# A change to a kernel

A Trainium2 kernel in raw Bass. Each change is traced through the code before it is run; then its result is given, and at the end why.

## The inputs

From the reference program:

~~~python
kernel_name = 'mk_decoder_preln_d1_seqx_r2_3ebc81'
~~~

The reference program's inputs, by name, type and shape:

~~~text
x: float32 [4, 2048, 512]
ctx_1024: float32 [4, 77, 512]
L0_attn_log_dt: float32 [64]
L0_attn_log_Lambda_real: float32 [64]
L0_attn_Lambda_imag: float32 [64]
L0_attn_V: complex64 [64, 64]
L0_attn_Vinv: complex64 [64, 64]
L0_xattn_Wq: float32 [512, 512]
L0_xattn_Wk: float32 [512, 512]
L0_xattn_Wv: float32 [512, 512]
L0_xattn_Wo: float32 [512, 512]
L0_ffn_W_exp: float32 [512, 2048]
L0_ffn_b_exp: float32 [2048]
L0_ffn_up_weights: float32 [11, 1024, 2, 2]
L0_ffn_up_bias: float32 [2048]
L0_ffn_down_weights: float32 [11, 1024, 2, 2]
L0_ffn_W_con: float32 [2048, 512]
L0_ffn_b_con: float32 [512]
L0_ffn_down_bias: float32 [512]
~~~

## The kernel

This version passes the check below. Parts that the changes do not touch are left out, as marked.

~~~python
import concourse.bass as bass
from concourse import mybir
from contextlib import ExitStack
import math
def decoder_layer(nc, x, ctxT, log_dt, log_re, lam_im, vt, vinv, wqT, wkT, wvT, woT, wexpT, bexp, upbias,
                  lo_up, lo_dn, hi_up, hi_dn, wcon, bcon, dbias, ident_in, out):
    F32, F32R, I32 = mybir.dt.float32, mybir.dt.float32r, mybir.dt.int32
    ALU = mybir.AluOpType
    ACT = mybir.ActivationFunctionType
    AX = mybir.AxisListType
    P = 128
    NB, S, D = x.shape
    HS = vt.shape[0]
    L = ctxT.shape[2] // x.shape[0]
# ... lines 15 to 17 left out
    KC = D // P
    HPC = P // HD
    CK = HPC * L
    LP = L + L % 2
# ... lines 22 to 24 left out
    CKP = 2 * P + KU
    VW = [2 * HD, HPC * HD, HPC * HD]
    V_AT = [0, VW[0], VW[0] + VW[1], sum(VW)]
    assert 2 * L <= P + L and 2 * P < CK <= 2 * P + KB
    MC = HID // P
    LOS = 7
    HIS = 4
    LOW = lo_up.shape[1]
    GT = 512
    LG = P // MC
    XS = 5
    STAGES = 8
    T = GT // P
    NG = NB * S // GT
# ... lines 39 to 48 left out
    x_g = x.rearrange("t (g p) d -> g p t d", p=P)
    x1_d = nc.dram_tensor("x1_scratch", [NB * S, D], F32).ap()
    x2_d = nc.dram_tensor("x2_scratch", [NB * S, D], F32).ap()
    x1_st = x1_d.rearrange("(t g p) d -> g p t d", t=NB, p=P)
# ... lines 53 to 55 left out
    kt_d = nc.dram_tensor("kt_scratch", [2, P, KC, NB * L], F32).ap()
    VT = -(-NB * L // P)
    v_rows = [min(P, NB * L - P * i) for i in range(VT)]
    v_d = nc.dram_tensor("v_scratch", [2, NB * L, D], F32).ap()
# ... lines 60 to 67 left out
    WB, RING, GR = 2, 7, 4
    wup_d = nc.dram_tensor("wup_scratch", [P, UNITS, 2, HW], F32).ap()
    wdn_d = nc.dram_tensor("wdn_scratch", [P, UNITS, 2, HW], F32).ap()
    raw = lambda a: a.bitcast(F32)
    rows = lambda w: w.rearrange("(k p) n -> p k n", p=P)
    base = -(-nc.sbuf_base // 64) * 64
    class Region:
        def __init__(self, at):
            self.at = at
        def put(self, name, shape, dt):
            size = 4 * math.prod(shape[1:])
            t = nc.alloc_sbuf_tensor_at(name, shape, dt, offset=self.at)
            self.at += -(-size // 32) * 32
            return t
# ... lines 82 to 99 left out
    xa = r1.put("xa", [P, XS, T, D], F32)
    wa_at = r1.at
    xu = r1.put("xu", [P, MC, D], F32)
    yg = nc.alloc_sbuf_tensor_at("yg", [P, MC, D], F32, offset=wa_at)
    mq_up_at = r1.at
# ... lines 105 to 111 left out
    rh = r1.put("rh", [P, NB * HS], F32R)
    rl = r1.put("rl", [P, NB * HS], F32R)
    wb_at = r1.at
    xg = r1.put("xg", [P, MC, D], F32)
    yd = nc.alloc_sbuf_tensor_at("yd", [P, MC, D], F32, offset=wb_at)
    wgd_at = r1.at
    wgd = r1.put("wgd", [P, LOW], F32)
    wgu_at = r1.at
    wgu = r1.put("wgu", [P, LOW], F32)
# ... lines 121 to 124 left out
    stage = [nc.alloc_sbuf_tensor_at(f"stage{i}", [P, D], F32, offset=at) for i, at in enumerate(stage_at)]
    paths = [r1.put(n, [P, MC, MC], F32) for n in ("path_up", "path_dn")]
    be = r1.put("be", [P, MC], F32)
    ubs = r1.put("ubs", [P, MC], F32)
    bg = r1.put("bg", [P, MC], F32)
    ubg = r1.put("ubg", [P, MC], F32)
    bits = r1.put("bits", [P, HIS, 2], F32)
    same = r1.put("same", [P, LG], F32)
    sel, tree = [], []
    for m, n in enumerate(("up", "dn")):
# ... lines 135 to 142 stand in the diff
    rs = Region(wb_at)
    wk = rs.put("wk", [P, KC, D], F32)
    wv = rs.put("wv", [P, KC, D], F32)
    vsh = rs.put("vsh", [P, VT, D], F32R)
    vsl = rs.put("vsl", [P, VT, D], F32R)
    assert rs.at <= wgd_at
    half_at = lambda t, i: xt1_at + 4 * KC * GT * (2 * t + i)
    hw = [nc.alloc_sbuf_tensor_at(n, [P, MC, HIS, MC // 2, 2, 2], F32, offset=at) for n, at in (("hw_up", mq_up_at), ("hw_dn", mq_dn_at))]
    rt = Region(half_at(1, 1))
    sm = rt.put("sm", [HS, 32], F32)
    vt_s = rt.put("vt_s", [HS, HS, 2], F32)
    vi_s = rt.put("vi_s", [HS, HS, 2], F32)
    vr, vi, avr, avi, avn, t0, t1 = (rt.put(n, [HS, HS], F32) for n in ("vr", "vi", "avr", "avi", "avn", "t0", "t1"))
    ur2, ui2, un2 = (rt.put(n, [HS, 2, HS], F32) for n in ("ur2", "ui2", "un2"))
    wr2 = [rt.put(f"wr2_{k}", [HS, 2 * HS], F32) for k in range(NB - 1)]
    wi2 = [rt.put(f"wi2_{k}", [HS, 2 * HS], F32) for k in range(NB - 1)]
    assert rt.at <= half_at(1, 1) + 4 * KC * GT
# ... lines 160 to 163 left out
    wq_raw = nc.alloc_sbuf_tensor_at("wq_raw", [P, KC, D], F32, offset=r2.at)
# ... lines 165 to 172 left out
    assert r2.at <= xt1_at
# ... lines 174 to 182 left out
    wo_raw = nc.alloc_sbuf_tensor_at("wo_raw", [P, KC, D], F32, offset=r2.at)
# ... lines 184 to 192 left out
    assert r2.at <= nc.sbuf_usable_end
# ... lines 194 to 196 left out
    assert prep.at <= gap_end
    r3 = Region(free_first)
    X = r3.put("X", [P, 2 * T, D], F32)
# ... lines 200 to 205 left out
    assert len(spots) >= 2 * PROD
    xth, xtl = [], []
    for i, o in enumerate((0, 3, 1, 2, 6, 5, 4)):
        xth.append((o, nc.alloc_sbuf_tensor_at(f"xth{o}", [P, 2, GT], F32R, offset=spots[2 * i])))
        xtl.append((o, nc.alloc_sbuf_tensor_at(f"xtl{o}", [P, 2, GT], F32R, offset=spots[2 * i + 1])))
    xth, xtl = [t for _, t in sorted(xth, key=lambda v: v[0])], [t for _, t in sorted(xtl, key=lambda v: v[0])]
    U = nc.alloc_sbuf_tensor_at("U", [P, 4, GT], F32, offset=after_keep + 4 * T * D)
    before = spots[-1] + 8 * GT
    r3 = Region(before + -(-(free_values - before) // (4 * GT)) * 4 * GT)
    assert r3.at - free_values <= 4 * GT
# ... lines 216 to 225 left out
    ob = nc.alloc_sbuf_tensor_at("ob", [P, D], F32, offset=places.pop(0))
    for at in spots[2 * PROD:]:
        places += [at, at + 4 * GT]
    assert len(places) >= 4 * HC
    G = [[nc.alloc_sbuf_tensor_at(f"G{q}_{c}", [P, GT], F32, offset=places[4 * c + q]) for c in range(HC)] for q in range(4)]
    ob2 = nc.alloc_sbuf_tensor_at("ob2", [P, D], F32, offset=places[4 * HC - 1])
    lo_at = [MC * (2 ** (s + 1) - 2) for s in range(LOS + 1)]
    tup = wgu[:, lo_at[LOS - 1]:lo_at[LOS]]
    tdn = wgd[:, lo_at[LOS - 1]:lo_at[LOS]]
    with ExitStack() as ctx:
        def sem(name):
            return ctx.enter_context(nc.semaphore(name))
        ps = ctx.enter_context(nc.psum_tensor("ps", [P, 8, 512], F32))
        s5_loaded, ident_loaded, kctx_loaded, wv_loaded = (
            sem(n) for n in ("s5_loaded", "ident_loaded", "kctx_loaded", "wv_loaded"))
        lo_loaded = [sem("lo_up_loaded"), sem("lo_dn_loaded")]
        xu_loaded = [sem(f"xu_loaded{q}") for q in range(4)]
        bias_loaded = sem("bias_loaded")
        yg_loaded = [sem(f"yg_loaded{q}") for q in range(4)]
        hw_loaded = [sem("hw_up_loaded"), sem("hw_dn_loaded")]
# ... lines 246 to 248 left out
        s5_act, s5_dve, s5_pe = sem("s5_act"), sem("s5_dve"), sem("s5_pe")
        r_zero, r_hi, r_lo = sem("r_zero"), sem("r_hi"), sem("r_lo")
        kv_pe, kv_hi, kv_lo = sem("kv_pe"), sem("kv_hi"), sem("kv_lo")
        kt_stored, v_stored = sem("kt_stored"), sem("v_stored")
        lo_step, tup_ready, tdn_ready = sem("lo_step"), sem("tup_ready"), sem("tdn_ready")
# ... lines 254 to 256 left out
        x_loaded, x1_stored = [sem(f"x_loaded{i}") for i in range(XS)], sem("x1_stored")
        ln_step, ln_var, ln_pow, ln_ready = sem("ln_step"), sem("ln_var"), sem("ln_pow"), sem("ln_ready")
        half_ready, xn1_ready = sem("half_ready"), sem("xn1_ready")
# ... lines 260 to 351 left out
        for h in range(HPC):
            r = 0
            while r < L:
                c, at = divmod(h * L + r, P)
                n = min(L - r, P - at)
                pieces += [(h, r, n, c, at)] + [(h, r, n, c, at + KB)] * (c == 2)
                r += n
        assert [(h, c) for h, _, _, c, _ in pieces] == [(0, 0), (1, 0), (1, 1), (2, 1), (3, 1), (3, 2), (3, 2)]
        def split3(pe, bank, parts, first=True, last=True, go_on=False):
            n = 3 * len(parts)
            i = 0
            for ah, al, bh, bl in parts:
                for a, b in ((ah, bh), (ah, bl), (al, bh)):
                    mm = pe.matmul(bank, a, b, start=first and i == 0, stop=last and i == n - 1, skip_group_check=go_on)
# ... lines 366 to 374 stand in the diff
        x_turns = lambda g: 16 * (g // XS + 1)
        group_end = lambda g: sum(PER_GROUP[:g + 1])
        def pieces_at(g, c):
            first, m = group_end(g) - PER_GROUP[g], PER_GROUP[g]
# ... lines 379 to 382 left out
        @block.sync
        def _(sp):
            for k, v in enumerate((log_dt, log_re, lam_im)):
# ... lines 386 to 424 stand in the diff
            def load_v(b):
                for hl, t in ((0, vh), (1, vl)):
                    for h, r, n, c, at in pieces:
                        to = V_AT[c] + h * HD
                        src = v_d[hl, b * L + r:b * L + r + n, :].rearrange("k (f n) -> k f n", f=KC)
                        sp.dma_start(raw(t[at:at + n, :, to:to + HD]),
# ... lines 431 to 452 left out
            def bias_rows(n):
# ... lines 454 to 456 left out
                elif n == DL + 3:
                    staged(DL)
                    sp.dma_start(ubs[:, :], b_d[1].rearrange("a (q p) -> p (a q)", p=P), allow_slow_non_contiguous=True).then_inc(ubs_loaded, 16)
            def quarter(g):
                if YG_AT <= g < YG_AT + 4:
                    q = g - YG_AT
                    sp.wait_ge(piece_pe, LU + 4 * q + 4)
                    w = wcon.rearrange("(p j) n -> p j n", j=MC)
                    sp.dma_start(yg[:, 4 * q:4 * q + 4, :], w[:, 4 * q:4 * q + 4, :]).then_inc(yg_loaded[q], 16)
# ... lines 466 to 471 stand in the diff
                    q = g - YD_AT
                    staged(BL)
                    sp.wait_ge(piece_pe, UH + 4 * q + 4)
                    by_chunk = wh_d.rearrange("(c p) n -> p c n", p=P)
                    sp.dma_start(yd[:, 4 * q:4 * q + 4, :], by_chunk[:, 4 * q:4 * q + 4, :]).then_inc(yd_loaded[q], 16)
            for g in range(NG):
                for c in range(KC):
# ... lines 479 to 484 stand in the diff
                        if g and g + 4 < NG:
                            load_x(g + 4)
                        quarter(g)
# ... lines 488 to 492 left out
                sp.dma_start(x1_st[g], xa[:, xslot(g), :, :]).then_inc(x1_stored, 16)
# ... lines 494 to 523 left out
            def store_wc(n):
# ... lines 525 to 529 left out
                sp.dma_start(to[:, :, 0], raw(wc_h[:, :, :])).then_inc(wc_stored, 16)
# ... lines 531 to 536 left out
            for g in range(2, NG - 2):
# ... lines 538 to 541 left out
                if b and g % GB == 0:
                    if b < NB - 1:
# ... lines 544 to 549 left out
            def load_ring(n):
                p, b = divmod(n, UNITS)
# ... lines 552 to 554 left out
                sp.dma_start(raw(ring[:, n % RING]), d[:, WB * b:WB * (b + 1)]).then_inc(w_loaded[n % RING], 16)
# ... lines 556 to 605 left out
        def _(pool):
# ... lines 607 to 609 left out
            def low_paths(w, up, loaded, ready, stages=range(1, LOS)):
                pool.wait_ge(loaded, 16)
                for s in stages:
                    n = 2 ** s
                    old, new = w[:, lo_at[s - 1]:lo_at[s]], w[:, lo_at[s]:lo_at[s + 1]]
                    if up:
                        new = new.rearrange("p (c o l) -> p c o l", o=2, l=n)
                        old = old.rearrange("p (c l) -> p c l", l=n).unsqueeze(2).broadcast_to([P, MC, 2, n])
                    else:
                        new = new.rearrange("p (h o) -> p h o", o=2)
                        old = old.unsqueeze(2).broadcast_to([P, MC * n, 2])
                    ins = nc.gpsimd.tensor_tensor(new, new, old, ALU.mult)
                    if s < LOS - 1:
# ... lines 623 to 629 stand in the diff
                pool.wait_ge(half_ready, 1)
                pool.wait_ge(ln_var, n + 1)
                nc.gpsimd.tensor_tensor(rstd[:, :], var_e[:, :], mhalf[:, :], ALU.pow).then_inc(ln_pow, 1)
# ... lines 633 to 640 stand in the diff
                eye = same[:, :].unsqueeze(1).broadcast_to([P, MC * MC, LG])
                nc.gpsimd.tensor_tensor(out, path, eye, ALU.mult).then_inc(mq_ready, 1)
            picks = Link(pool, pool_sel)
# ... lines 644 to 650 left out
            def pick_bit(m, n):
                b = n if m else HIS - 1 - n
                pool.wait_ge(bits_step, 1)
                pool.wait_ge(hw_loaded[m], 16)
                q = MC // 2 >> n
                if m == 0:
                    own = hw[0][:, :, b].rearrange("p j q o i -> p j (q o) i")
                    pick(sel[0][b][:, :, :, :].rearrange("p j q o -> p j (q o)"), own[:, :, 0:2 * q, 0], own[:, :, 0:2 * q, 1], b, [P, MC, 2 * q])
                else:
                    own = hw[1][:, :, b, 0:MC // 2:1 << n]
                    pick(sel[1][b][:, :, :, :], own[:, :, :, 0, :], own[:, :, :, 1, :], b, [P, MC, q, 2])
                for s in range(b) if m == 0 else range(b + 1, HIS):
                    w = hw[m][:, :, s].rearrange("p j q o i -> p j q (o i)")
# ... lines 664 to 669 left out
            def join(m):
# ... lines 671 to 673 left out
                for s, out in zip(at[1:], (tree[m][0][:, :, :], tree[m][1][:, :, :], paths[m][:, :, :])):
# ... lines 675 to 678 left out
                        w = w.rearrange("p j l o -> p j o l")
                    else:
                        new = out.rearrange("p j (h i) -> p j h i", i=2)
# ... lines 682 to 697 stand in the diff
                if g == 5:
                    for n in range(1, HIS):
                        pick_bit(0, n)
# ... lines 701 to 716 left out
            pool.wait_ge(bias_loaded, 32)
            nc.gpsimd.tensor_tensor(up_b[:, :], ubs[:, :], ubg[:, :], ALU.add).then_inc(upb_ready, 1)
            def norm(g, has):
                if not has(0):
                    return
                if has(1):
                    rsqrt(NG + 1 + g, xn2_ready, g + 1)
# ... lines 724 to 727 left out
                for t in range(T):
                    pool.wait_ge(rinv_ready, T * g + t + 1)
                    e = es[t % 2][:, :, 0:CK].rearrange("p f (h k) -> p f h k", k=L)
                    r = rinv[:, t % 2, :].rearrange("p (f h) -> p f h", f=KC)
                    for f in range(KC):
                        mul = nc.gpsimd.tensor_tensor(e[:, f], e[:, f], r[:, f].unsqueeze(2).broadcast_to([P, HPC, L]), ALU.mult)
                    mul.then_inc(p_ready, 1)
                    if g == NG - 1 and t == 1:
                        rsqrt(2 * NG, xn2_ready, NG)
                    if g == NG - 1 and t == T - 1:
                        rsqrt(2 * NG + 1, xn3_ready, 1)
# ... lines 739 to 758 left out
            for p in range(NP):
                if p < NP - 1:
                    for i in range(2):
                        rsqrt(2 * NG + 2 * p + 2 + i, xn3_ready, 2 * p + 2 + i)
# ... lines 763 to 773 left out
        def _(act):
            A = nc.scalar.activation
            col = lambda k: sm[:, k:k + 1]
            act.wait_ge(s5_dve, 1)
            A(col(13), col(12), ACT.Sin)
            A(col(14), col(12), ACT.Sin, scale=0.5).then_inc(s5_act, 1)
            def apply_tile(xs, xn, t):
                return A(xn[:, t, :], xs[:, t, :], ACT.Identity, bias=nmr[:, t:t + 1], scale=rstd[:, t:t + 1])
# ... lines 782 to 785 left out
            def apply1(g, tiles=range(T)):
                act.wait_ge(ln_ready, g + 1)
                after(act, t1_done, KC * g)
                for t in tiles:
                    pairs = xn1[:, t // 2 * 2 * D:(t // 2 + 1) * 2 * D].rearrange("p (b t n) -> p t b n", t=2, n=HS)
                    A(pairs[:, t % 2], xa[:, xslot(g), t, :].rearrange("p (b n) -> p b n", n=HS), ACT.Identity,
                      bias=nmr[:, t:t + 1], scale=rstd[:, t:t + 1]).then_inc(xn1_ready, 1)
            def hi1_piece(g, c):
                act.wait_ge(t1_done, KC * g + c + 1)
                A(xt1h[:, g % 2, c, :], ps[:, c, :], ACT.Copy).then_inc(hi1_done, 1)
# ... lines 796 to 806 stand in the diff
                for h in range(min(2, NB - k)):
# ... lines 808 to 821 stand in the diff
                after(act, stage_out[n % STAGES], 16 * (n // STAGES))
                rows = 1 if BL <= n < UH or BH <= n < DL else P
                ins = A(stage[n % STAGES][0:rows, :], bank[0:rows], ACT.Copy)
                ins.then_inc(piece_act, 1)
            def apply2(g):
                act.wait_ge(ln_ready, NG + g + 1)
                apply(x1[:, g % 4], xn2, xn2_ready)
# ... lines 829 to 836 stand in the diff
                        if g + 1 < NG:
# ... lines 838 to 843 stand in the diff
                        A(wqh[:, :, :], wq_raw[:, :, :], ACT.Copy, scale=SCALE).then_inc(wq_hi, 1)
                    if g == NG - 1 and c == 2:
                        apply2(0)
# ... lines 847 to 862 left out
            def raw_x(p, i, bank, to=None):
# ... lines 864 to 867 left out
                A(rawx[:, to // 2, to % 2, :], ps[:, bank, :], ACT.Copy).then_inc(x3_raw, 1)
            def hi_x3(p, o):
                act.wait_ge(x3_raw, 8 * p + (8 if p or o not in (B11, B21) else 4))
                after(act, x3_mix, 4 * p + MIX_BEFORE[o])
                A(xth[o][:, :, :], rawx[:, X_SOURCE[o]], ACT.Copy).then_inc(x3_hi, 1)
            def high_weights(n):
                act.wait_ge(wc_ready, n + 1)
                A(wc_h[:, :, :], wc_s[:, :, :], ACT.Copy).then_inc(wc_hi, 1)
            def load_table(func):
                act.wait_ge(half_ready, 1)
                A(unused[:, :], mhalf[:, 0:1], func)
            load_table(ACT.Exp)
            his = Slots(act_hi, HI_SLOTS)
            def attn_act(g, has):
                his.start()
                def hi(out, n):
# ... lines 884 to 887 left out
                    his.done(A(out, bank, ACT.Copy), hi_slot(g, n))
# ... lines 889 to 902 left out
                def exp(t):
                    if has(0):
                        act.wait_ge(top_ready, T * g + t + 1)
                        for h in range(HB, HPC):
                            for f in range(KC):
                                at, j = h * KC + f, f * HPC + h
                                e = A(es[t % 2][:, f, h * L:(h + 1) * L], ps[:, h, f * LP:f * LP + L], ACT.Exp,
# ... lines 910 to 914 left out
                        e = es[t % 2][:, :, 0:HB * L]
                        A(e, e, ACT.Exp).then_inc(exp_done, 1)
# ... lines 917 to 935 left out
                if g == 1:
                    act.wait_ge(wo_loaded, 16)
                    A(woh[:, :, :], wo_raw[:, :, :], ACT.Copy).then_inc(wo_hi, 1)
# ... lines 939 to 985 left out
            def gelu(p, c, q, i, chunk, src=None):
# ... lines 987 to 989 left out
                A(dst, dst if src is None else src, ACT.Gelu, bias=up_b[:, chunk:chunk + 1]).then_inc(gelu_done, 1)
            def hi_g(p, e):
                o, c = divmod(e, HC)
# ... lines 993 to 1005 left out
                A(gh[e % GR][:, :], src, ACT.Copy).then_inc(g_hi, 1)
            for p in range(NP):
                more = p < NP - 1
                for c in range(HC):
# ... lines 1010 to 1016 left out
                    A(U[:, 2 - 2 * (c % 2)], ps[:, 4 * (c % 2) + UP_BANK[A11], :], ACT.Copy).then_inc(first_copied, 1)
# ... lines 1018 to 1030 left out
                for e in range(GR, UNITS):
# ... lines 1032 to 1034 left out
                    if e == HC - 1 + GR:
                        act.wait_ge(unit_done, dn_unit(p, HC - 1))
                        act.wait_ge(up_sum, summed(p, HC - 1, SUM_12))
                        A(U[:, 0:2], ps[:, DN_BANK[A11]:DN_BANK[A11] + 2, :], ACT.Copy).then_inc(first_copied, 1)
# ... lines 1039 to 1044 left out
        def _(dve):
            V = nc.vector
            col = lambda k: sm[:, k:k + 1]
            link = Link(dve, ln_step)
# ... lines 1049 to 1068 left out
            V.tensor_scalar(col(12), col(11), PI_CLAMP, -PI_CLAMP, ALU.min, ALU.max).then_inc(s5_dve, 1)
# ... lines 1070 to 1076 left out
            V.tensor_copy(vi[:, :], vt_s[:, :, 1]).then_inc(s5_dve, 1)
# ... lines 1078 to 1084 left out
            link(V.tensor_scalar(t1[:, :], vr[:, :], col(17), None, ALU.mult))
            V.scalar_tensor_tensor(avr[:, :], vr[:, :], col(16), t0[:, :], ALU.mult, ALU.add)
            link(V.scalar_tensor_tensor(avi[:, :], vi[:, :], col(16), t1[:, :], ALU.mult, ALU.add))
            V.tensor_scalar(avn[:, :], avi[:, :], -1.0, None, ALU.mult).then_inc(s5_dve, 1)
            setup_steps = link.n
            def spread(xs, tiles):
                for t in tiles:
                    ins = V.bn_stats(st[:, t, :], xs[:, t, :])
                return ins
            def moments(n, others=(None,) * 4):
                link = Link(dve, ln_step, setup_steps + LN_STEPS * n + 1)
                if others[0]:
                    others[0]()
                dve.wait_ge(ln_step, setup_steps + LN_STEPS * n + 1)
                after(dve, ln_ready, n)
                V.tensor_tensor(msum[:, :], st[:, :, 1], st[:, :, 4], ALU.add)
                V.tensor_tensor(nsq[:, :], st[:, :, 1], st[:, :, 4], ALU.subtract)
                link(V.tensor_tensor(sq[:, :], st[:, :, 2], st[:, :, 5], ALU.add), others[1])
                V.tensor_scalar(nmean[:, :], msum[:, :], -0.5, None, ALU.mult)
                link(V.tensor_tensor(nsq[:, :], nsq[:, :], nsq[:, :], ALU.mult), others[2])
                link(V.scalar_tensor_tensor(sq[:, :], nsq[:, :], D / 4, sq[:, :], ALU.mult, ALU.add), others[3])
                V.tensor_scalar(var_e[:, :], sq[:, :], 1.0 / D, EPS, ALU.mult, ALU.add).then_inc(ln_var, 1)
            def stats(n, xs, *others):
                spread(xs, range(T)).then_inc(ln_step, 1)
                moments(n, *others)
            def stats1(g, *others):
                dve.wait_ge(x_loaded[xslot(g)], x_turns(g) if xslot(g) in [xslot(o) for o in range(g)] else 16)
                stats(g, xa[:, xslot(g)], *others)
            def bit_masks():
                dve.wait_ge(ident_loaded, 16)
                V.tensor_reduce(same[:, :], ident[:, :].rearrange("p (c l) -> p l c", l=LG), AX.X, ALU.add)
                for b in range(HIS):
                    cols = ident[:, :].rearrange("p (a v r) -> p v a r", v=2, r=LG << b)
                    for v in range(2):
# ... lines 1119 to 1139 stand in the diff
                    half = slice(h * HS, (h + 1) * HS)
                    cols = slice((k + h) * HS, (k + h + 1) * HS)
# ... lines 1142 to 1154 stand in the diff
                ins = spread(x1[:, g % 4], tiles)
                if tiles[-1] == T - 1:
                    ins.then_inc(ln_step, 1)
            def moments2(g):
                moments(NG + g)
            def lo_pre(out, hi, n):
                dve.wait_ge(pre_hi, n + 1)
# ... lines 1162 to 1168 stand in the diff
                    lows[0]()
                    lows[1]()
                    lows = lows[2:]
                for c in range(KC):
                    n = KC * g + c
                    if g == NG - 1 and c == KC - 1:
                        for o in range(KC):
                            lo_pre(xt2l[:, o, :], xt2h[:, o, :], o)
# ... lines 1177 to 1185 stand in the diff
                    spread2(0, range(T))
                    moments2(0)
            spread2(1, range(T))
# ... lines 1189 to 1191 left out
            def spread3(g):
                dve.wait_ge(x2_loaded[g % 2], 16 * (g // 2) + 16)
                spread(X[:, g % 2 * T:(g % 2 + 1) * T], range(T)).then_inc(ln_step, 1)
            def mix_weights(n):
                link = Link(dve, wc_step, 2 * n)
                two = lambda o, a, b, op: V.tensor_tensor(wc_s[:, o], wc_s[:, a], wc_s[:, b], op)
# ... lines 1198 to 1203 left out
            def low_weights(n, part):
                dve.wait_ge(wc_hi, n + 1)
                ops = slice(0, 4) if part == 0 else slice(4, PROD)
                sub(wc_s[:, ops], wc_s[:, ops], wc_h[:, ops]).then_inc(wc_lo, 1)
# ... lines 1208 to 1221 left out
            def lo_x3(p, o):
                dve.wait_ge(x3_hi, x_split(p, o))
                sub(xtl[o][:, :, :], rawx[:, X_SOURCE[o]], xth[o][:, :, :]).then_inc(x3_lo, 1)
            los = Slots(dve_slot, SLOTS)
            def attn_dve(g, has):
                los.start()
                def lo(out, hi, n):
# ... lines 1229 to 1232 left out
                    los.done(sub(out, bank, hi), n)
# ... lines 1234 to 1253 left out
                def shift(t):
# ... lines 1255 to 1257 left out
                    sc = ps[:, 0:HPC, 0:KC * LP].rearrange("p h (f k) -> p h f k", k=LP)[:, :, :, 0:L]
# ... lines 1259 to 1263 left out
                    V.tensor_tensor(es[t % 2][:, :, 0:HB * L].rearrange("p f (h k) -> p h f k", k=L), sc[:, 0:HB],
                                    mx[:, 0:HB].unsqueeze(3).broadcast_to([P, HB, KC, L]), ALU.subtract).then_inc(e_ready, 1)
                def sums(t):
# ... lines 1267 to 1270 left out
                    V.tensor_reduce(rsum[:, t % 2, :].rearrange("p (f h) -> p f h", f=KC)[:, :, 0:HB],
                                    es[t % 2][:, :, 0:HB * L].rearrange("p f (h k) -> p f h k", k=L), AX.X, ALU.add).then_inc(sum_step, 1)
# ... lines 1273 to 1316 left out
                if g == NG:
                    moments(2 * NG + 1)
# ... lines 1319 to 1327 left out
                if g == 1:
                    dve.wait_ge(wo_hi, 1)
                    sub(wol[:, :, :], wo_raw[:, :, :], woh[:, :, :]).then_inc(wo_lo, 1)
# ... lines 1331 to 1345 left out
                if g == NG - 1:
                    moments(2 * NG)
# ... lines 1348 to 1384 left out
            def lo_g(p, e):
                o, c = divmod(e, HC)
# ... lines 1387 to 1389 left out
                sub(gl[e % GR][:, :], src, gh[e % GR][:, :]).then_inc(g_lo, 1)
# ... lines 1391 to 1453 left out
            for p in range(NP):
                more = p < NP - 1
                for c in range(HC):
# ... lines 1457 to 1465 left out
                    def look(ts):
                        for t in ts:
# ... lines 1468 to 1471 left out
                            if t == T - 1:
                                ins.then_inc(ln_step, 1)
                                moments(2 * NG + n)
# ... lines 1475 to 1515 left out
                        dn_add(p, DN_AT.index(e))
        @block.tensor
        def _(pe):
# ... lines 1519 to 1533 stand in the diff
                    two(ps[0:HS, 0, 128:256], vr[:, :], U[0], vi[:, :], U[2])
                    mm = two(ps[0:HS, 0, 256:384], vr[:, :], U[1], vi[:, :], U[0])
                else:
                    pe.wait_ge(s5_dve, 3 + k)
                    wr, wi = wr2[k - 1][:, :], wi2[k - 1][:, :]
                    mm = two(ps[:, k, 0:HS], wr, avr[:, :], wi, avn[:, :])
                    if k < NB - 1:
# ... lines 1541 to 1552 stand in the diff
                    for b in range(2 * KC):
                        c, at = b // 2, (2 * (b % 2) + h) * P
                        if h == 0 and b % 2 == 0 and (not isinstance(g, int) or g):
                            pe.wait_ge(lo1_done, KC * g + c - 3)
                        mm = pe.transpose(ps[:, c, at:at + P], xn1[:, (h * 2 * KC + b) * P:(h * 2 * KC + b + 1) * P], ident[:, :])
                        if h == 1 and b % 2 == 1:
                            mm.then_inc(t1_done, 1)
            def out1(g, c):
# ... lines 1561 to 1563 left out
                for b in range(2):
                    for h in range(2):
                        at = (2 * b + h) * P
                        sl, w = slice(at, at + P), (NB - 2 * h) * HS
                        out_at = (b + 1) * NB * HS
                        mm = split3(pe, ps[:, 4 + n % 2, out_at - w:out_at],
                                    [(xt1h[:, g % 2, c, sl], xt1l[:, g % 2, c, sl], rh[:, 0:w], rl[:, 0:w])],
                                    first=(h == 0), last=(h == 1))
                mm.then_inc(s5_done, 1)
            def piece(n):
                after(pe, piece_act, max(n - 1, 0))
                bank = ps[:, 6 + n % 2, :]
                if n < DH:
                    c = n - LU
                    if c == 0:
                        pe.wait_ge(tup_ready, 1)
                    if c % 4 == 0:
                        pe.wait_ge(xu_loaded[c // 4], 16)
                    mm = pe.matmul(bank, tup[:, c * P:(c + 1) * P], xu[:, c, :], start=True, stop=True)
                elif n < BL:
                    j = n - DH
# ... lines 1585 to 1588 left out
                    mm = pe.matmul(bank, mq[1][:, j, :], yg[:, j, :], start=True, stop=True)
                elif n < UH:
                    if n == BL:
                        pe.wait_ge(bias_loaded, 32)
                    for i in range(4):
                        c = 4 * (n - BL) + i
                        mm = pe.matmul(bank[0:1, i * P:(i + 1) * P], be[:, c:c + 1], tup[:, c * P:(c + 1) * P], start=True, stop=True)
                elif n < BH:
# ... lines 1597 to 1601 left out
                    for i in range(KC):
                        cols = slice(i * P, (i + 1) * P)
                        mm = pe.matmul(bank[:, cols], xg[:, j, cols], mq[0][:, j, :], start=True, stop=True)
                elif n < DL:
                    if n == BH:
                        pe.wait_ge(bg_loaded, 16)
                    for i in range(4):
                        j = 4 * (n - BH) + i
                        mm = pe.matmul(bank[0:1, i * P:(i + 1) * P], bg[:, j:j + 1], mq[0][:, j, :], start=True, stop=True)
                else:
                    c = n - DL
                    if c == 0:
                        pe.wait_ge(tdn_ready, 1)
                    if c % 4 == 0:
                        pe.wait_ge(yd_loaded[c // 4], 16)
                    mm = pe.matmul(bank, tdn[:, c * P:(c + 1) * P], yd[:, c, :], start=True, stop=True)
                mm.then_inc(piece_pe, 1)
            def turn2(bank, c):
                for t in range(T):
                    mm = pe.transpose(bank[:, t * P:(t + 1) * P], xn2[:, t, c * P:(c + 1) * P], ident[:, :])
                return mm
            def query(bank, o):
                cols = slice(o * P, (o + 1) * P)
                return split3(pe, bank, [(wqh[:, k, cols], wql[:, k, cols], xt2h[:, k, :], xt2l[:, k, :]) for k in range(KC)])
# ... lines 1626 to 1636 stand in the diff
                        for k in range(KC):
                            turn2(ps[:, k, :], k).then_inc(pre_pe, 1)
                    for n in pieces_at(g, c):
                        piece(n)
# ... lines 1641 to 1647 left out
            def turn3(p, i, bank):
                pe.wait_ge(xn3_ready, 2 * p + (2 if p else 1 + i // 2 % 2))
                grp, f = i // 2 % 2, i // 4 * 2 + i % 2
                for t in range(T):
                    mm = pe.transpose(ps[:, bank, t * P:(t + 1) * P], X[:, grp * T + t, f * P:(f + 1) * P], ident[:, :])
                mm.then_inc(x3_pe, 1)
            slots = Slots(pe_slot, SLOTS)
            def attn_pe(g, has):
# ... lines 1656 to 1664 left out
                def scores(t):
# ... lines 1666 to 1678 left out
                    for f in range(KC):
                        cols = slice(f * LP, (f + 1) * LP)
                        for i, (q, k) in enumerate(((q_hi, kh), (q_hi, kl), (q_lo, kh))):
                            for h in range(HPC):
                                at = slice(h * HD, (h + 1) * HD)
                                mm = pe.matmul(ps[:, h, cols], q[at, f, tok], k[at, b, f, :], start=(i == 0), stop=(i == 2))
                    mm.then_inc(s_done, 1)
                def turn_p(t, d):
# ... lines 1687 to 1689 left out
                    for q in range(3):
                        b = bank(P_SLOT[t] + q)
                        for j in range(4):
                            keys = es[t % 2][:, j, q * P:min(q * P + P, CKP)]
                            mm = pe.transpose(b[0:keys.shape[1], j * P:(j + 1) * P], keys, ident[:, :])
                        slots.done(mm, P_SLOT[t] + q)
# ... lines 1696 to 1701 left out
                def values(f):
# ... lines 1703 to 1711 left out
                    for i, (c, v, pt) in enumerate(passes):
                        mm = pe.matmul(b[0:VW[c]], v[:, f, V_AT[c]:V_AT[c + 1]], pt,
                                       start=(i == 0), stop=(i == len(passes) - 1))
                    slots.done(mm, V_SLOT[f])
# ... lines 1716 to 1815 left out
            def down(p, e):
                j, c = divmod(e, HC)
# ... lines 1818 to 1835 left out
                for t in range(T):
                    tok = slice(t * P, (t + 1) * P)
                    out = ps[:, DN_BANK[j] + t // 2, t % 2 * HW:(t % 2 + 1) * HW]
                    mm = split3(pe, out, [(gh[e % GR][:, tok], gl[e % GR][:, tok], wh, wl)],
                                first=c == 0 and t % 2 == 0 and j in (A11, S2, S3, S1), last=c == HC - 1, go_on=True)
                    if p == NP - 1 and e == UNITS - 1 and t == T // 2 - 1:
                        mm.then_inc(last_half, 1)
                mm.then_inc(unit_done, 1)
# ... lines 1844 to 1873 left out
def kernel(**inputs):
# ... lines 1875 to 1885 left out
    arrays = {
# ... lines 1887 to 1898 left out
        "bexp": by_chunk(get("L0_ffn_b_exp")),
        "upbias": by_chunk(get("L0_ffn_up_bias")),
        "lo_up": f(_inner_paths(up_w, 7, True)),
        "lo_dn": f(_inner_paths(dn_w, 7, False)),
        "hi_up": wide(up_w),
        "hi_dn": wide(dn_w),
# ... lines 1905 to 1918 left out
~~~

## The check

Each version is built for the chip and then run in the instruction-level simulator with its race detector on. The run must end, and the outputs must be finite and agree with the reference within bounds. A version can fail by a data race, a semaphore race, a deadlock, NaN or inf, wrong values, a read of memory that it has not written, or a refusal by the build. The simulator fills memory that was never written with NaN and refuses most reads of bytes that still belong to an earlier tile.

## Change 1, to the kernel above

~~~diff
--- before.py
+++ after.py
@@ -135,8 +135,9 @@
         sel.append([r1.put(f"sel_{n}{b}", [P, MC, 1 << (b if m == 0 else HIS - 1 - b), 2], F32) for b in range(HIS)])
         tree.append([r1.put(f"tree_{n}{i}", [P, MC, 4 << i], F32) for i in range(2)])
     assert r1.at <= nc.sbuf_usable_end, (r1.at, nc.sbuf_usable_end)
+    cT = nc.alloc_sbuf_tensor_at("cT", [P, KC, NB * L], F32, offset=mq_up_at)
+    assert KC * NB * L <= MC * P
     rs = Region(after_keep + 4 * T * D)
-    cT = rs.put("cT", [P, KC, NB * L], F32)
     kth = rs.put("kth", [P, KC, NB * L], F32R)
     ktl = rs.put("ktl", [P, KC, NB * L], F32R)
     assert rs.at <= after_keep + 4 * 3 * T * D
@@ -366,9 +367,9 @@
                     i += 1
             return mm
         LU, DH, BL, UH, BH, DL = 0, MC, 2 * MC, 2 * MC + 4, 3 * MC + 4, 3 * MC + 8
-        YG_AT, XG_AT, YD_AT = 1, 4, 9
+        YG_AT, XG_AT, YD_AT = 3, 6, 10
         PIECES = 4 * MC + 8
-        PER_GROUP = [6, 6, 4, 4, 4, 4, 4, 4, 4, 4, 4, 4, 4, 5, 5, 6]
+        PER_GROUP = [0, 3, 5, 5, 5, 5, 5, 5, 5, 5, 5, 5, 5, 5, 5, 4]
         assert sum(PER_GROUP) == PIECES and len(PER_GROUP) == NG
         stage_turns = lambda n, i: 16 * ((n - i + STAGES - 1) // STAGES)
         xslot = lambda g: (g + 3) % XS
@@ -386,39 +387,41 @@
                 sp.dma_start(sm[:, k:k + 1], v).then_inc(s5_loaded, 16)
             sp.dma_start(vt_s[:, :, :], vt).then_inc(s5_loaded, 16)
             sp.dma_start(vi_s[:, :, :], vinv).then_inc(s5_loaded, 16)
+            def load_x(g):
+                sp.dma_start(xa[:, xslot(g), :, :], x_g[g]).then_inc(x_loaded[xslot(g)], 16)
+            load_x(0)
             sp.dma_start(ident[:, :], ident_in).then_inc(ident_loaded, 16)
             sp.dma_start(cT[:, :, :], ctxT).then_inc(kctx_loaded, 16)
             sp.dma_start(wk[:, :, :], rows(wkT)).then_inc(kctx_loaded, 16)
+            sp.dma_start(wgu[:, :], lo_up).then_inc(lo_loaded[0], 16)
+            load_x(1)
             sp.dma_start(wv[:, :, :], rows(wvT)).then_inc(wv_loaded, 16)
-            sp.dma_start(wgu[:, :], lo_up).then_inc(lo_loaded[0], 16)
-            def load_x(g):
-                sp.dma_start(xa[:, xslot(g), :, :], x_g[g]).then_inc(x_loaded[xslot(g)], 16)
-            load_x(0)
+            load_x(2)
             sp.dma_start(wgd[:, :], lo_dn).then_inc(lo_loaded[1], 16)
-            load_x(1)
             by_row = lambda w: w.rearrange("q s k e -> q (s k e)").unsqueeze(0).broadcast_to([MC, P, HIS * (MC // 2) * 4])
             wexp_v = wexpT.rearrange("(c p) n -> p c n", p=P)
-            for q in range(4):
+            def load_xu(q):
                 sp.dma_start(xu[:, 4 * q:4 * q + 4, :], wexp_v[:, 4 * q:4 * q + 4, :]).then_inc(xu_loaded[q], 16)
-                if q == 0:
-                    load_x(2)
-                if q == 1:
-                    sp.dma_start(hw[1][:, :, :, :, :, :], by_row(hi_dn)).then_inc(hw_loaded[1], 16)
-            sp.dma_start(be[:, :], bexp).then_inc(bias_loaded, 16)
-            sp.dma_start(ubg[:, :], upbias.rearrange("(l j) c -> c l j", j=MC), allow_slow_non_contiguous=True).then_inc(bias_loaded, 16)
+            load_xu(0)
+            load_xu(1)
             sp.wait_ge(kv_lo, KC)
             sp.dma_start(kt_d[0], raw(kth[:, :, :])).then_inc(kt_stored, 16)
             sp.dma_start(kt_d[1], raw(ktl[:, :, :])).then_inc(kt_stored, 16)
-            sp.wait_ge(kv_lo, KC + VT)
-            for hl, t in ((0, vsh), (1, vsl)):
-                full = NB * L // P
-                sp.dma_start(v_d[hl, 0:full * P].rearrange("(i p) n -> p i n", p=P), raw(t[:, 0:full, :])).then_inc(v_stored, 16)
-                sp.dma_start(v_d[hl, full * P:], raw(t[0:v_rows[full], full, :])).then_inc(v_stored, 16)
+            load_xu(2)
             sp.wait_ge(kt_stored, 32)
             load_x(3)
+            sp.dma_start(hw[1][:, :, :, :, :, :], by_row(hi_dn)).then_inc(hw_loaded[1], 16)
+            load_xu(3)
             load_x(4)
-            sp.dma_start(hw[0][:, :, :, :, :, :], by_row(hi_up)).then_inc(hw_loaded[0], 16)
-            sp.wait_ge(v_stored, 64)
+            sp.dma_start(be[:, :], bexp).then_inc(bias_loaded, 16)
+            sp.dma_start(ubg[:, :], upbias.rearrange("(l j) c -> c l j", j=MC), allow_slow_non_contiguous=True).then_inc(bias_loaded, 16)
+            def store_v():
+                sp.wait_ge(kv_lo, KC + VT)
+                for hl, t in ((0, vsh), (1, vsl)):
+                    full = NB * L // P
+                    sp.dma_start(v_d[hl, 0:full * P].rearrange("(i p) n -> p i n", p=P), raw(t[:, 0:full, :])).then_inc(v_stored, 16)
+                    sp.dma_start(v_d[hl, full * P:], raw(t[0:v_rows[full], full, :])).then_inc(v_stored, 16)
+                sp.dma_start(hw[0][:, :, :, :, :, :], by_row(hi_up)).then_inc(hw_loaded[0], 16)
             def load_k(b):
                 for hl, t in ((0, kh), (1, kl)):
                     sp.dma_start(raw(t[:, b % 2, :, 0:L]), kt_d[hl, :, :, b * L:(b + 1) * L]).then_inc(k_loaded, 16)
@@ -466,6 +469,7 @@
                 if XG_AT <= g < XG_AT + 4:
                     q = g - XG_AT
                     staged(DH)
+                    sp.wait_ge(v_stored, 64)
                     by_group = wl_d.rearrange("(p j) n -> p j n", j=MC)
                     sp.dma_start(xg[:, 4 * q:4 * q + 4, :], by_group[:, 4 * q:4 * q + 4, :]).then_inc(xg_loaded[q], 16)
                 if YD_AT <= g < YD_AT + 4:
@@ -479,6 +483,8 @@
                     for n in pieces_at(g, c):
                         piece_out(n)
                         bias_rows(n)
+                    if g == 2 and c == 0:
+                        store_v()
                     if c == 1:
                         if g:
                             stored(sp, x1_stored, g - 1)
@@ -623,7 +629,6 @@
                         link(ins)
                     else:
                         ins.then_inc(ready, 1)
-            low_paths(wgu, True, lo_loaded[0], tup_ready, range(1, LOS - 1))
             nc.gpsimd.memset(mhalf[:, :], -0.5).then_inc(half_ready, 1)
             def rsqrt(n, read, count):
                 after(pool, read, count)
@@ -633,8 +638,9 @@
                 pool.wait_ge(ln_pow, n + 1)
                 nc.gpsimd.tensor_tensor(nmr[:, :], nmean[:, :], rstd[:, :], ALU.mult).then_inc(ln_ready, 1)
             rsqrt(0, xn1_ready, 0)
+            low_paths(wgu, True, lo_loaded[0], tup_ready, range(1, LOS - 1))
+            rsqrt(1, xn1_ready, T)
             low_paths(wgu, True, lo_loaded[0], tup_ready, range(LOS - 1, LOS))
-            rsqrt(1, xn1_ready, T)
             def high_matrix(m):
                 out = mq[m][:, :, :].rearrange("p j (c l) -> p (j c) l", l=LG)
                 path = paths[m][:, :, :].rearrange("p j c -> p (j c)").unsqueeze(2).broadcast_to([P, MC * MC, LG])
@@ -682,16 +688,16 @@
                         old = first.unsqueeze(3).broadcast_to([P, MC, n, 2])
                     picks(nc.gpsimd.tensor_tensor(new, old, w, ALU.mult))
                     first, n = out, 2 * n
-            low_paths(wgd, False, lo_loaded[1], tdn_ready)
             for g in range(NG - 1):
                 rsqrt(g + 2, xn1_ready, T * (g + 2))
                 if g == 0:
+                    low_paths(wgd, False, lo_loaded[1], tdn_ready)
+                if g == 1:
                     pick_bit(1, 0)
-                if g == 1:
+                if g == 2:
                     for n in range(1, HIS):
                         pick_bit(1, n)
                     join(1)
-                if g == 2:
                     high_matrix(1)
                 if g == 4:
                     pick_bit(0, 0)
@@ -796,11 +802,17 @@
             def hi1(g):
                 for c in range(KC):
                     hi1_piece(g, c)
-            for f in range(KC):
+            def key_hi(f):
                 act.wait_ge(kv_pe, f + 1)
                 A(kth[:, f, :], ps[:, 4 + f, 0:NB * L], ACT.Copy).then_inc(kv_hi, 1)
+            def value_hi(k):
+                act.wait_ge(kv_pe, KC + k + 1)
+                A(vsh[0:v_rows[k], k, :], ps[0:v_rows[k], 6 + k % 2, :], ACT.Copy).then_inc(kv_hi, 1)
             act.wait_ge(r_zero, 1)
             for k in range(NB):
+                if k == NB - 1:
+                    key_hi(0)
+                    apply1(0, range(2))
                 act.wait_ge(s5_pe, k + 1)
                 if k < NB - 1:
                     act.wait_ge(s5_dve, 4 + k)
@@ -808,14 +820,13 @@
                     half = slice(h * HS, (h + 1) * HS)
                     hi = A(rh[half, (k + h) * HS:(k + h + 1) * HS], ps[half, k, 0:HS], ACT.Copy, scale=2.0)
                 hi.then_inc(r_hi, 1)
-                if k == VT - 1:
-                    apply1(0)
-                if k < VT:
-                    act.wait_ge(kv_pe, KC + k + 1)
-                    A(vsh[0:v_rows[k], k, :], ps[0:v_rows[k], 4 + k, :], ACT.Copy).then_inc(kv_hi, 1)
+            apply1(0, range(2, T))
+            key_hi(1)
             for c in range(KC):
                 hi1_piece(0, c)
+            key_hi(2)
             apply1(1)
+            key_hi(3)
             def piece_back(n):
                 act.wait_ge(piece_pe, n + 1)
                 bank = ps[:, 6 + n % 2, :]
@@ -829,8 +840,6 @@
             def hi_pre(out, n):
                 act.wait_ge(pre_pe, n + 1)
                 A(out, ps[:, n % KC, :], ACT.Copy).then_inc(pre_hi, 1)
-            act.wait_ge(tup_ready, 1)
-            act.wait_ge(tdn_ready, 1)
             for g in range(NG):
                 for c in range(KC):
                     for d in {0: (0, 1), 1: (2, 3)}.get(c, ()):
@@ -838,6 +847,12 @@
                             hi1_piece(g + 1, d)
                     if c > 1 and g + 2 < NG:
                         apply1(g + 2, range(2 * c - 4, 2 * c - 2))
+                    if g == 0 and c > 1:
+                        value_hi(c - 2)
+                    if g == 1 and c == 0:
+                        value_hi(2)
+                        act.wait_ge(tup_ready, 1)
+                        act.wait_ge(tdn_ready, 1)
                     if g == NG - 2 and c == 1:
                         act.wait_ge(wq_loaded, 16)
                         act.wait_ge(x1_stored, 16 * (NG - 4))
@@ -1119,21 +1134,24 @@
                         ins = V.tensor_reduce(bits[:, b, v:v + 1], cols[:, v], AX.XY, ALU.add)
                 ins.then_inc(bits_step, 1)
             sub = lambda o, a, b: V.tensor_tensor(o, a, b.bitcast(F32), ALU.subtract)
-            bit_masks()
-            for f in range(KC):
+            def key_lo(f):
                 dve.wait_ge(kv_hi, f + 1)
                 sub(ktl[:, f, :], ps[:, 4 + f, 0:NB * L], kth[:, f, :]).then_inc(kv_lo, 1)
-            for k in range(NB):
+            def value_lo(k):
+                dve.wait_ge(kv_hi, KC + k + 1)
+                n = v_rows[k]
+                sub(vsl[0:n, k, :], ps[0:n, 6 + k % 2, :], vsh[0:n, k, :]).then_inc(kv_lo, 1)
+            for k in range(NB - 1):
                 dve.wait_ge(s5_pe, k + 1)
-                if k < NB - 1:
-                    V.tensor_copy(wr2[k][:, :], ps[0:HS, k, 128:128 + 2 * HS])
-                    V.tensor_copy(wi2[k][:, :], ps[0:HS, k, 256:256 + 2 * HS]).then_inc(s5_dve, 1)
-                if k < VT:
-                    dve.wait_ge(kv_hi, KC + k + 1)
-                    n = v_rows[k]
-                    sub(vsl[0:n, k, :], ps[0:n, 4 + k, :], vsh[0:n, k, :]).then_inc(kv_lo, 1)
-                if k < 2:
-                    stats1(k)
+                V.tensor_copy(wr2[k][:, :], ps[0:HS, k, 128:128 + 2 * HS])
+                V.tensor_copy(wi2[k][:, :], ps[0:HS, k, 256:256 + 2 * HS]).then_inc(s5_dve, 1)
+                if k == 0:
+                    dve.wait_ge(x_loaded[xslot(0)], 16)
+                    spread(xa[:, xslot(0)], range(0, 2))
+                if k == 1:
+                    spread(xa[:, xslot(0)], range(2, T)).then_inc(ln_step, 1)
+                    moments(0)
+            key_lo(0)
             for k in range(NB):
                 dve.wait_ge(r_hi, k + 1)
                 for h in range(min(2, NB - k)):
@@ -1142,13 +1160,13 @@
                     lo = V.scalar_tensor_tensor(rl[half, cols], ps[half, k, 0:HS], 2.0,
                                                 rh[half, cols].bitcast(F32), ALU.mult, ALU.subtract)
                 lo.then_inc(r_lo, 1)
+            key_lo(1)
             def lo1_piece(g, c):
                 dve.wait_ge(hi1_done, KC * g + c + 1)
                 sub(xt1l[:, g % 2, c, :], ps[:, c, :], xt1h[:, g % 2, c, :]).then_inc(lo1_done, 1)
-            def lo1(g):
-                for c in range(KC):
-                    lo1_piece(g, c)
-            lo1(0)
+            stats1(1, [lambda c=c: lo1_piece(0, c) for c in range(KC)])
+            key_lo(2)
+            key_lo(3)
             def spread2(g, tiles):
                 if tiles[0] == 0:
                     dve.wait_ge(x1_loaded, 16 * g + 16)
@@ -1162,7 +1180,7 @@
                 sub(out, ps[:, n % KC, :], hi).then_inc(pre_lo, 1)
             for g in range(NG):
                 lows = [lambda c=c: lo1_piece(g + 1, c) for c in range(KC)] if g + 1 < NG else []
-                if g + 2 < NG:
+                if g + 2 < NG and g:
                     stats1(g + 2, [lows[0], lows[1], None, None])
                     lows = lows[2:]
                 elif g == NG - 2:
@@ -1177,9 +1195,16 @@
                     dve.wait_ge(s5_done, n + 1)
                     xs = xa[:, xslot(g), :, c * P:(c + 1) * P].rearrange("p t (b n) -> p b t n", b=2)
                     V.tensor_tensor(xs, xs, ps[:, 4 + n % 2, :].rearrange("p (b t n) -> p b t n", b=2, t=T), ALU.add).then_inc(x1_ready, 1)
-                    if c == 0:
+                    if c == 0 and g:
                         for low in lows:
                             low()
+                    if g == 0 and c == 1:
+                        stats1(2, lows)
+                    if g == 0 and c in (1, 2):
+                        value_lo(c - 1)
+                    if g == 1 and c == 0:
+                        value_lo(2)
+                        bit_masks()
                 if g == NG - 2:
                     dve.wait_ge(wq_hi, 1)
                     V.scalar_tensor_tensor(wql[:, :, :], wq_raw[:, :, :], SCALE, raw(wqh[:, :, :]), ALU.mult, ALU.subtract).then_inc(wq_lo, 1)
@@ -1519,15 +1544,21 @@
             def two(bank, a, b, c, d):
                 pe.matmul(bank, a, b, start=True, stop=False)
                 return pe.matmul(bank, c, d, start=False, stop=True)
-            pe.wait_ge(kctx_loaded, 32)
-            for f in range(KC):
-                for k in range(KC):
+            def keys(n, m):
+                for i in range(n, m):
+                    f, k = divmod(i, KC)
                     mm = pe.matmul(ps[:, 4 + f, 0:NB * L], wk[:, k, f * P:(f + 1) * P], cT[:, k, :], start=(k == 0), stop=(k == KC - 1))
+                    if k == KC - 1:
+                        mm.then_inc(kv_pe, 1)
+            def values_in(k):
+                pe.wait_ge(wv_loaded, 16)
+                pe.wait_ge(kv_lo, k + 3)
+                for c in range(KC):
+                    mm = pe.matmul(ps[0:v_rows[k], 6 + k % 2, :], cT[:, c, k * P:k * P + v_rows[k]], wv[:, c, :], start=(c == 0), stop=(c == KC - 1))
                 mm.then_inc(kv_pe, 1)
             flat = lambda w: w[:, :, :].rearrange("q a p -> q (a p)")
             pe.wait_ge(s5_dve, 2)
             U = (flat(ur2), flat(ui2), flat(un2))
-            pe.wait_ge(wv_loaded, 16)
             for k in range(NB):
                 if k == 0:
                     two(ps[:, 0, 0:HS], U[0], vr[:, :], U[2], vi[:, :])
@@ -1541,12 +1572,9 @@
                         two(ps[0:HS, k, 128:256], avr[:, :], wr, avn[:, :], wi)
                         mm = two(ps[0:HS, k, 256:384], avr[:, :], wi, avi[:, :], wr)
                 mm.then_inc(s5_pe, 1)
-                if k == VT:
-                    break
-                pe.wait_ge(kv_lo, k + 1)
-                for c in range(KC):
-                    mm = pe.matmul(ps[0:v_rows[k], 4 + k, :], cT[:, c, k * P:k * P + v_rows[k]], wv[:, c, :], start=(c == 0), stop=(c == KC - 1))
-                mm.then_inc(kv_pe, 1)
+                if k == 0:
+                    pe.wait_ge(kctx_loaded, 32)
+                keys(2 * k, 2 * k + 2)
             def t1(g):
                 for h in range(2):
                     pe.wait_ge(xn1_ready, T * g + 2 * h + 2)
@@ -1626,11 +1654,23 @@
             pe.wait_ge(ident_loaded, 16)
             pe.wait_ge(r_lo, NB)
             t1(0)
-            pe.wait_ge(kv_lo, KC + VT)
+            keys(2 * KC, 3 * KC)
             for g in range(NG):
-                if g + 1 < NG:
+                if g and g + 1 < NG:
                     t1(g + 1)
                 for c in range(KC):
+                    if g == 0:
+                        if c == 1:
+                            keys(3 * KC, 4 * KC)
+                        if c == 2:
+                            t1(1)
+                        if c < 2:
+                            pe.wait_ge(kv_lo, c + 1)
+                        else:
+                            values_in(c - 2)
+                    if g == 1 and c == 0:
+                        values_in(2)
+                        pe.wait_ge(kv_lo, KC + VT)
                     if g == NG - 1 and c == KC - 1:
                         pe.wait_ge(xn2_ready, 1)
                         pe.wait_ge(lo1_done, KC * NG)
~~~

### Trace

1. Inventory, in diff order.
   - cT moves from the `rs` region to `mq_up_at`.
   - YG_AT, XG_AT, YD_AT and PER_GROUP change; group 0 now has no pieces.
   - SP's loads are reordered, and the V stores become `store_v()`, called at g=2, c=0.
   - `quarter` gains a wait on v_stored 64.
   - Pool runs `rsqrt(0)` and `rsqrt(1)` earlier, and moves the wgd paths and picks later.
   - ACT gets `key_hi`, `value_hi` (banks 6 + k%2) and a split `apply1(0)`.
   - DVE gets `key_lo`, `value_lo`, a later `bit_masks`, and `stats1(1)` and `stats1(2)` interleaved with low pieces.
   - PE gets `keys(n, m)` (banks 4..7) and `values_in(k)` (banks 6 + k%2), both placed among the S5 steps and inside the group loop.

2. Sizes. D=512 gives KC=4, and PER_GROUP has NG=16 entries. `x_g` puts x's leading dimension t on xa's T=4, so NB=4. The asserted pieces need 3L < 256 < 4L, so NB*L lies between 257 and 341 and VT=3. The new PER_GROUP sums to 0+3+13*5+4=72. PIECES is 4*16+8=72 if MC=16, which agrees with `4 * q` quarters up to 16. That count closes.

3. cT at `mq_up_at`: is it overwritten before its last read? It holds 4*NB*L floats, asserted within MC*P. The names sharing that address include hw_up. hw_up's load now comes after `sp.wait_ge(kv_lo, KC + VT)` in `store_v`, and the seventh kv_lo follows the last `values_in`. That wait closes the overlap with hw_up. mq_up's own writes come from `high_matrix(0)`, which follows `pick_bit(0, ...)` and its wait on hw_loaded[0].

4. Key banks. `keys(2k, 2k+2)` for k=0..3 covers i=0..7, so f=0 goes to bank 4 and f=1 to bank 5; kv_pe reaches 1 after k=1 and 2 after k=3. `keys(8, 12)` fills bank 6 after `t1(0)`. `keys(12, 16)` fills bank 7 at g=0, c=1. Does out1 collide? out1 writes bank 4 + n%2. At c=0 PE waits kv_lo 1 (bank 4 drained by `key_lo(0)`), at c=1 kv_lo 2 (bank 5). The S5 results use banks 0..3, so their groups sit in other banks. This closes, and it also shows that out1(0, c) is meant to follow the waits of iteration c.

5. Start-up order: can the setup stall? DVE at k=0 raises s5_dve to 4, at k=1 to 5, at k=2 to 6. PE waits 3+k, that is 4, 5, 6. ACT at k=3 needs kv_pe 1 (met after PE's k=1), and `apply1(0, range(2))` needs ln_ready 1. `moments(0)` on DVE at k=1 raises ln_var, and Pool's `rsqrt(0)` now precedes low_paths. DVE's `key_lo(0)` waits kv_hi 1 from ACT, then r_hi 1..4. PE then passes `r_lo, NB` and `t1(0)`. No cycle here.

6. First low pieces. `stats1(1, ...)` runs lo1_piece(0, 0..3), whose hi1_done values 1..4 come from ACT after `t1(0)`. ACT then takes `key_hi(2)` (kv_pe 3), `apply1(1)` (ln_ready 2 from Pool's `rsqrt(1)` after xn1_ready 4) and `key_hi(3)` (kv_pe 4, issued by PE at c=1 after out1(0,0)). DVE's `key_lo(2)` and `key_lo(3)` raise kv_lo to 4. This proceeds.

7. Group 0 values. At c=2 PE runs `t1(1)` (xn1_ready 8, lo1_done c+1) and `values_in(0)` (kv_lo 3, bank 6). At c=3 it runs `values_in(1)` (kv_lo 4, bank 7). ACT's `value_hi(0)` and `value_hi(1)` follow its hi1 pieces and halves of apply1(2). DVE at c=1 runs `stats1(2, lows)`, then `value_lo(0)` (kv_lo 5), and after the c=2 add `value_lo(1)` (kv_lo 6). DVE's c=2 add needs out1(0,2), which PE issues before `values_in(1)`. So this group closes too, with kv_lo at 6.

8. Group 1, c=0 on PE: `values_in(2)` waits `kv_lo, k + 3` = 5, which is met, and raises kv_pe to 7. The next line is `pe.wait_ge(kv_lo, KC + VT)`, that is 7. Who gives the seventh increment? Only `value_lo(2)` on DVE, since the key_lo calls give 4 and value_lo gives 3.

9. Where does DVE issue `value_lo(2)`? In iteration g=1, c=0 the printed order is `dve.wait_ge(s5_done, n + 1)` with n=4, so s5_done >= 5; the x add; the low pieces; then `if g == 1 and c == 0: value_lo(2)`. The Trainium skill's PSUM page gives VectorE's queue as strict FIFO, so `value_lo(2)` cannot go ahead of that wait.

10. Who raises s5_done to 5? out1 ends with `mm.then_inc(s5_done, 1)`, once per (g, c). Four come from group 0. Could the fifth, out1(1,0), be issued by PE before the wait on 7? Its call lies in the left-out lines 1641 to 1647, which come after `piece(n)` in the c loop, hence after the added block. The printed lines before the loop are `t1(0)` and `keys(2 * KC, 3 * KC)`, with no out1, so a one-ahead scheme has no prologue, and the waits of step 4 place out1(g, c) behind its own iteration's block. The tensor-engine page of the Trainium skill lets only LDWEIGHTS be pulled ahead; matmuls keep program order.

11. The cycle: PE waits for kv_lo 7, kv_lo 7 needs DVE's `value_lo(2)`, DVE waits for s5_done 5, and s5_done 5 needs PE's out1(1,0) behind its own wait. ACT's `value_hi(2)` can complete (kv_pe 7 is given), but it does not free DVE. Before the change this kv_lo wait stood ahead of the whole loop and DVE's value subtractions were ahead of its group loop, so no such loop existed.

12. Remaining places, briefly. SP's `store_v` at g=2 waits kv_lo 7 and would only stall behind the same cycle. The v_stored wait in `quarter` comes at g=6, after `store_v`. The picks on Pool at g=1 and g=2 need bits_step from `bit_masks`, which sits behind the same DVE wait.

13. Weighing: banks 4..7, the cT overlap and the setup order close by printed waits. The PE/DVE cycle at group 1, c=0 occurs on every schedule, before any output exists. The forecast is a hang. The residual doubt is the left-out out1 call site.

Verdict before the run: it deadlocks (chance of passing: 5 in 100).

### Result

The version deadlocked.

~~~text
DeadlockException: Deadlock detected!
simulate(): machine quiescent with 21 timeline(s) still parked — deadlock:
  core 0 I-13607: parked on SemWait { wait: SyncWait { sync_type: semaphore, id: 137, ant_name: Some("kv_lo"), wait_mode: sem_ge_imm, wait_value: Some(7), wait_reg: None }, receive_overhead_ns: 12 }
  core 0 I-2013: parked on SemWait { wait: SyncWait { sync_type: semaphore, id: 143, ant_name: Some("bits_step"), wait_mode: sem_ge_imm, wait_value: Some(1), wait_reg: None }, receive_overhead_ns: 8 }
  core 0 I-252: parked on SemWait { wait: SyncWait { sync_type: semaphore, id: 146, ant_name: Some("piece_act"), wait_mode: sem_ge_imm, wait_value: Some(1), wait_reg: None }, receive_overhead_ns: 0 }
  core 0 I-3021: parked on SemWait { wait: SyncWait { sync_type: semaphore, id: 145, ant_name: Some("piece_pe"), wait_mode: sem_ge_imm, wait_value: Some(1), wait_reg: None }, receive_overhead_ns: 8 }
  core 0 I-7788: parked on SemWait { wait: SyncWait { sync_type: semaphore, id: 170, ant_name: Some("s5_done"), wait_mode: sem_ge_imm, wait_value: Some(5), wait_reg: None }, receive_overhead_ns: 7 }
[cut]
~~~

## Trying a fix

Steps 8 to 11 found this fault: the printed message parks `kv_lo` at 7 and `s5_done` at 5. A repair can issue `value_lo(2)` ahead of DVE's wait while PE's wait still guards bank 6 from `piece(0)`. `bit_masks()` can stay behind; no engine's wait precedes it cyclically.

~~~diff
--- before.py
+++ after.py
@@ -1193,4 +1193,6 @@
                         for o in range(KC):
                             lo_pre(xt2l[:, o, :], xt2h[:, o, :], o)
+                    if g == 1 and c == 0:
+                        value_lo(2)
                     dve.wait_ge(s5_done, n + 1)
                     xs = xa[:, xslot(g), :, c * P:(c + 1) * P].rearrange("p t (b n) -> p b t n", b=2)
@@ -1204,5 +1206,4 @@
                         value_lo(c - 1)
                     if g == 1 and c == 0:
-                        value_lo(2)
                         bit_masks()
                 if g == NG - 2:
~~~

`value_lo(2)` now needs only `kv_hi` 7. ACT gives it after `value_hi(2)`, which follows PE's `t1(2)` and `values_in(2)`, both ahead of PE's wait. DVE's `stats1(3, ...)` needs only `t1(2)` and the ACT pieces before `value_hi(2)`. So `kv_lo` reaches 7 and PE goes on to the group's output. Counts and banks are unchanged. The remaining risk is an address overlap or a later ordering slip in left-out lines that the hang hid. Chance of passing: 82 in 100.

The patched version passed the check.

The pass confirms the cycle and the cure: `value_lo(2)` ahead of DVE's wait breaks it, and bank 6 stays guarded. The patched version was not run on a chip. The forecast's "needs only `t1(2)`" is false: `stats1(3)` also waits for x's load and, through `after(dve, ln_ready, n)`, for Pool's `rsqrt(2)`. The patch gives up no part of the change.

## Why change 1 failed

The rule comes from the code and the Trainium skill's PSUM page: VectorE's queue is strict FIFO and matmuls keep program order, so a wait on one of these queues holds back the work behind it. In the kernel before the change the full-count wait stood ahead of PE's group loop, and all value subtractions ahead of DVE's. A chip would hang too: the same queues and semaphore waits form the cycle.

The trace in hindsight. The forecast of a deadlock was right, and steps 8 to 11 decided it. One detail of step 1 is false: `values_in` is called only inside the group loop, not among the S5 steps, where only `keys` is called. The forecast does not rest on it.

Steps 4, 6, 7 and 10 rested on the left-out call of out1, placed by inference in its own iteration. The parked values settle that doubt for group 1, and the pass of the patched version fits it. Step 12's remark on the picks is borne out by the parked wait on bits_step. The patched version showed no second fault, as the trace had named none.

To carry over. When set-up work is interleaved into a group loop, check for each full-count wait that the producer of the last increment is not queued behind a wait for work that the waiting engine issues only afterwards.
